# Tail of the second GNN layer: residual kept in the output and added by accumulating DMA, clip before the transpose, upper product folded into the PSUM group

A Trainium2 kernel in raw Bass, reviewed for correctness before it was run.

## The reference

~~~python
import numpy as np
import jax
import jax.numpy as jnp
def _softmax(x, axis=-1):
    return jax.nn.softmax(x, axis=axis)
def _gelu(x):
    return jax.nn.gelu(x, approximate=True)
def _silu(x):
    return jax.nn.silu(x)
def _sigmoid(x):
    return jax.nn.sigmoid(x)
def _layernorm(x, axis=-1, eps=1e-05):
    m = jnp.mean(x, axis=axis, keepdims=True)
    v = jnp.var(x, axis=axis, keepdims=True)
    return (x - m) / jnp.sqrt(v + eps)
def _scatter_add(tgt, idx, src, axis=0):
    return tgt.at[idx].add(src)
def _segment_sum(src, seg, n):
    return jax.ops.segment_sum(src, seg, n)
kernel_name = 'mk_gnn_preln_d2_gnn_r8_f81a59'
def setup_inputs(seed: int=0):
    np.random.seed(seed)
    _w = jnp.asarray
    def _rec_inputs():
        import jax
        import jax.numpy as jnp
        _gk = jax.random.key(seed)
        x = -0.0002117 + 1 * jax.random.normal(jax.random.fold_in(_gk, 1), (6250, 256), jnp.float32)
        src = jax.random.randint(jax.random.fold_in(_gk, 2), (100000,), 0, 6250, jnp.int32)
        dst = jax.random.randint(jax.random.fold_in(_gk, 3), (100000,), 0, 6250, jnp.int32)
        _o = jnp.argsort(dst, stable=True)
        src = src[_o]
        dst = dst[_o]
        edge_attr_256 = 4.59472e-05 + 1.00006 * jax.random.normal(jax.random.fold_in(_gk, 13), (100000, 256), jnp.float32)
        return (x, src, dst, edge_attr_256)
    x, src, dst, edge_attr_256 = _rec_inputs()
    def _L0_gnn_setup():
        import jax, jax.numpy as jnp
        import numpy as np
        N, E, B, D, H = (12500, 312500, 64, 256, 8)
        DH = D // H
        key = jax.random.key(seed)
        ks = jax.random.split(key, 16)
        p = lambda k, shape: jax.random.normal(k, shape, dtype=jnp.float32) * 0.02
        return {'x': jax.random.normal(ks[0], (N, D), dtype=jnp.float32), 'edge_index': jax.random.randint(ks[1], (2, E), 0, N, dtype=jnp.int64), 'edge_attr': jax.random.normal(ks[2], (E, D), dtype=jnp.float32), 'u': jax.random.normal(ks[3], (B, D), dtype=jnp.float32), 'batch': jnp.sort(jax.random.randint(ks[4], (N,), 0, B, dtype=jnp.int64)), 'Wq': p(ks[5], (D, D)), 'bq': jnp.zeros((D,), jnp.float32), 'Wk': p(ks[6], (D, D)), 'bk': jnp.zeros((D,), jnp.float32), 'Wv': p(ks[7], (D, D)), 'bv': jnp.zeros((D,), jnp.float32), 'Wo': p(ks[8], (D, D)), 'bo': jnp.zeros((D,), jnp.float32), 'W1': p(ks[9], (D, 3 * D)), 'b1': jnp.zeros((D,), jnp.float32), 'W2': p(ks[10], (D, D)), 'b2': jnp.zeros((D,), jnp.float32)}
    _L0_gnn_all = _L0_gnn_setup()
    _L0_gnn_in = {k: v for k, v in _L0_gnn_all.items() if k in ('u', 'Wq', 'bq', 'Wk', 'bk', 'Wv', 'bv', 'Wo', 'bo', 'W1', 'b1', 'W2', 'b2')}
    del _L0_gnn_all
    def _L1_gnn_setup():
        import jax, jax.numpy as jnp
        import numpy as np
        N_NODES = 6250
        N_EDGES = 100000
        D = 256
        key = jax.random.key(seed)
        ks = jax.random.split(key, 10)
        h = jax.random.normal(ks[0], (N_NODES, D), dtype=jnp.float32)
        W1 = jax.random.normal(ks[1], (D, D), dtype=jnp.float32) * (1.0 / np.sqrt(D))
        b1 = jax.random.normal(ks[2], (D,), dtype=jnp.float32) * 0.01
        Wn = jax.random.normal(ks[3], (2 * D, D), dtype=jnp.float32) * (1.0 / np.sqrt(2 * D))
        bn = jax.random.normal(ks[4], (D,), dtype=jnp.float32) * 0.01
        w_param = jax.random.uniform(ks[5], (D,), dtype=jnp.float32) - 1.0
        b_param = jax.random.uniform(ks[6], (D,), dtype=jnp.float32) - 10.0
        src = jax.random.randint(ks[7], (N_EDGES,), 0, N_NODES, dtype=jnp.int64)
        dst = jax.random.randint(ks[8], (N_EDGES,), 0, N_NODES, dtype=jnp.int64)
        return {'h': h, 'W1': W1, 'b1': b1, 'Wn': Wn, 'bn': bn, 'w_param': w_param, 'b_param': b_param, 'src': src, 'dst': dst, 'num_nodes': N_NODES}
    _L1_gnn_all = _L1_gnn_setup()
    _L1_gnn_in = {k: v for k, v in _L1_gnn_all.items() if k in ('W1', 'b1', 'Wn', 'bn', 'w_param', 'b_param')}
    del _L1_gnn_all
    return {'x': x, 'src': src, 'dst': dst, 'edge_attr_256': edge_attr_256, 'L0_gnn_u': _L0_gnn_in['u'], 'L0_gnn_Wq': _L0_gnn_in['Wq'], 'L0_gnn_bq': _L0_gnn_in['bq'], 'L0_gnn_Wk': _L0_gnn_in['Wk'], 'L0_gnn_bk': _L0_gnn_in['bk'], 'L0_gnn_Wv': _L0_gnn_in['Wv'], 'L0_gnn_bv': _L0_gnn_in['bv'], 'L0_gnn_Wo': _L0_gnn_in['Wo'], 'L0_gnn_bo': _L0_gnn_in['bo'], 'L0_gnn_W1': _L0_gnn_in['W1'], 'L0_gnn_b1': _L0_gnn_in['b1'], 'L0_gnn_W2': _L0_gnn_in['W2'], 'L0_gnn_b2': _L0_gnn_in['b2'], 'L1_gnn_W1': _L1_gnn_in['W1'], 'L1_gnn_b1': _L1_gnn_in['b1'], 'L1_gnn_Wn': _L1_gnn_in['Wn'], 'L1_gnn_bn': _L1_gnn_in['bn'], 'L1_gnn_w_param': _L1_gnn_in['w_param'], 'L1_gnn_b_param': _L1_gnn_in['b_param']}
def reference(x, src, dst, edge_attr_256, L0_gnn_u, L0_gnn_Wq, L0_gnn_bq, L0_gnn_Wk, L0_gnn_bk, L0_gnn_Wv, L0_gnn_bv, L0_gnn_Wo, L0_gnn_bo, L0_gnn_W1, L0_gnn_b1, L0_gnn_W2, L0_gnn_b2, L1_gnn_W1, L1_gnn_b1, L1_gnn_Wn, L1_gnn_bn, L1_gnn_w_param, L1_gnn_b_param):
    import jax
    import jax.numpy as jnp
    def _L0_gnn_ref(x, edge_index, edge_attr, u, batch, Wq, bq, Wk, bk, Wv, bv, Wo, bo, W1, b1, W2, b2):
        import jax, jax.numpy as jnp
        import numpy as np
        N, E, B, D, H = (12500, 312500, 64, 256, 8)
        DH = D // H
        n = x.shape[0]
        row = edge_index[0]
        agg = jnp.zeros_like(x).at[row].add(edge_attr)
        uu = u[batch]
        q = (x @ Wq.T + bq).reshape(n, H, DH)
        k = (uu @ Wk.T + bk).reshape(n, H, DH)
        v = (uu @ Wv.T + bv).reshape(n, H, DH)
        scores = jnp.sum(q * k, axis=-1, keepdims=True) / jnp.sqrt(jnp.asarray(DH, x.dtype))
        w = jax.nn.softmax(scores, axis=-1)
        attn = (w * v).reshape(n, D)
        x_with_cond = attn @ Wo.T + bo
        h = jnp.concatenate([x, agg, x_with_cond], axis=1)
        h = jax.nn.relu(h @ W1.T + b1)
        return h @ W2.T + b2
    def _L1_gnn_ref(h, W1, b1, Wn, bn, w_param, b_param, src, dst, num_nodes):
        import jax, jax.numpy as jnp
        import numpy as np
        N_NODES = 6250
        N_EDGES = 100000
        D = 256
        h_in = h
        ht = jax.nn.relu(h @ W1 + b1)
        w = jnp.exp(w_param)
        msg = jax.nn.sigmoid(w * ht[src] + b_param)
        fsum = jax.ops.segment_sum(msg, dst, num_segments=num_nodes)
        s = jnp.clip(fsum, 1e-06, 0.9999999)
        c = (jnp.log(s / (1.0 - s)) - b_param) / w
        bundle = jnp.concatenate([ht, c], axis=1) @ Wn + bn
        norm = jnp.maximum(jnp.linalg.norm(bundle, axis=1, keepdims=True), 1e-12)
        out = jax.nn.relu(bundle / norm)
        return h_in + out
    edge_index = jnp.stack([src, dst])
    batch0 = jnp.zeros((6250,), jnp.int32)
    h = jnp.maximum(_layernorm(x, axis=-1), 0.0)
    x = x + _L0_gnn_ref(h, edge_index, edge_attr_256, L0_gnn_u, batch0, L0_gnn_Wq, L0_gnn_bq, L0_gnn_Wk, L0_gnn_bk, L0_gnn_Wv, L0_gnn_bv, L0_gnn_Wo, L0_gnn_bo, L0_gnn_W1, L0_gnn_b1, L0_gnn_W2, L0_gnn_b2)
    h = jnp.maximum(_layernorm(x, axis=-1), 0.0)
    x = x + _L1_gnn_ref(h, L1_gnn_W1, L1_gnn_b1, L1_gnn_Wn, L1_gnn_bn, L1_gnn_w_param, L1_gnn_b_param, src, dst, 6250)
    return x
_drawn_inputs = setup_inputs
def setup_inputs(seed=0):
    import zlib
    import numpy as np
    out = dict(_drawn_inputs(seed))
    spreads = {'L0_gnn_bq': (0.0, 0.1),
     'L0_gnn_bk': (0.0, 0.1),
     'L0_gnn_bv': (0.0, 0.8),
     'L0_gnn_bo': (0.0, 2.0),
     'L0_gnn_b1': (0.0, 1.202),
     'L0_gnn_b2': (0.0, 0.1)}
    factors = {'L0_gnn_u': 8.0,
     'L0_gnn_Wv': 8.0,
     'L0_gnn_Wo': 8.0,
     'L1_gnn_W1': 64.0,
     'L1_gnn_b1': 64.0,
     'L1_gnn_bn': 64.0,
     'L1_gnn_w_param': 55.837,
     'L1_gnn_b_param': 64.0,
     'L1_gnn_Wn': 5.9}
    for name, (base, spread) in spreads.items():
        noise = np.random.default_rng([zlib.crc32(name.encode()), seed]).standard_normal(out[name].shape)
        drawn = base * np.exp(spread * noise) if base else spread * noise
        out[name] = jnp.asarray(drawn.astype(out[name].dtype))
    for name, factor in factors.items():
        out[name] = (out[name] * factor).astype(out[name].dtype)
    return out
~~~

## The kernel before

This version passed the check below.

Parts that the change does not touch are left out, as marked.

~~~python
import itertools
from contextlib import ExitStack
import concourse.bass as bass
from concourse import mybir
F32, F16 = mybir.dt.float32, mybir.dt.float16
I32, I16 = mybir.dt.int32, mybir.dt.int16
ALU = mybir.AluOpType
ACT = mybir.ActivationFunctionType
AX = mybir.AxisListType.X
P = 128
N, E, D = 6250, 100000, 256
HEADS = 8
DH = D // HEADS
KD = D // P
WIN = 256
NW = -(-N // WIN)
CH = KD * WIN
NBLK = 2 * NW
SW = 128
NWS = -(-N // SW)
GROUPS = 5
SPREAD = 1
G1 = GROUPS - SPREAD
SORTS = G1 + GROUPS
EG = E // GROUPS
KP = 125
COLS = EG // KP
TILES = -(-EG // P)
TAILS = NWS - 1
JT = TILES + TAILS
JW = -(-JT // 4) * 4
LOADS = 8
NLOC = 160
BOTH = NLOC + TILES
TREST = TILES - P
TURN = 512 - P
RING = 64
SLOTS, TB = 5, 4
BEATS = -(-TILES // TB)
OHS = 12
QUAD = 4
SEGS = 7
WSEG = NWS // SEGS
BATCH = 4
BATCHES = COLS // BATCH
COLUMN_OPS = 4
COUNT_ATOM = SEGS
CC_ATOM = COUNT_ATOM + 3
PLACE_ATOM = CC_ATOM + 5
PRE_ATOM = PLACE_ATOM + 13
PW = 3
PRES = -(-NWS // PW)
TREE_ATOM = PRE_ATOM + PRES
SPLIT_ATOM = TREE_ATOM + 8
RANK_ATOMS = SPLIT_ATOM + 4
FINAL_ATOM = RANK_ATOMS + BATCHES * COLUMN_OPS + 5
TURN_ATOM = FINAL_ATOM + 5
BIAS_ATOM = FINAL_ATOM + 9
ATOMS = FINAL_ATOM + 13
LAG = 5
LAST_STEP = 146
CHB = 5
CBODIES = NW // CHB
LASTS = NW - CHB
OUT_LAG = 9
BSCALE = 2.0 ** -12
BMAX = 2.0 ** 65
EPS = 1e-5
FMAX = 3.4028234663852886e38
EB = 4
EB = 4
EBLK = EB * P
EBLKS = -(-SPREAD * EG // EBLK)
ELAST = (SPREAD * EG - (EBLKS - 1) * EBLK) // EB
EARLY = 16
ETILES = EB * EBLKS
COPIES = 4
AROWS = NBLK * P
FSLOTS = 4
PIECES = 8
FILLS = (4, 7, 7, 7)
PIECE = AROWS // P * D // PIECES
ESLOTS = 4
MSLOTS = 6
QSLOTS = 3
XLOADS = 16 * CBODIES
WBLOCK = 6
FIRST = WBLOCK + 1
STATS = 3
CSTEP = (EBLKS - FIRST) // (NW + 2)
# ... lines 91 to 93 left out
TAIL = N - (NBLK - 2) * P
VECS = ["bq", "bk", "bv", "bo", "b1", "lb1", "wp", "bp"]
# ... lines 96 to 104 left out
        self.mark(ins)
        self.sync()
def gnn_program(nc, a, out):
    ctx = ExitStack()
    with ctx:
        def sb(name, shape, dt=F32):
            return ctx.enter_context(nc.sbuf_tensor(name, shape, dt))
        def sem(name):
            return ctx.enter_context(nc.semaphore(name))
        y0_dram = nc.dram_tensor("y0_scratch", (NW, P, CH), F32).ap()
        aggc_dram = [nc.dram_tensor(f"agg_copy{r}", (AROWS, D), F32).ap() for r in range(COPIES)]
        pre_dram = nc.dram_tensor("pre_scratch", (NW, P, CH), F32).ap()
        h2t_dram = nc.dram_tensor("turned_scratch", (NW, P, CH), F32).ap()
        brow_dram = nc.dram_tensor("column_starts", (2, NWS * COLS), F16).ap()
        q_dram = nc.dram_tensor("ht_product", (NW, P, CH), F32).ap()
        g_dram = nc.dram_tensor("g_table", (NBLK * P, D), F32).ap()
        g_chunks = g_dram.rearrange("(c j p) f -> c p j f", p=P, j=2)
        agg = sb("agg", [P, NW * CH])
        store = sb("store", [P, (NW + 2 * CHB) * CH])
        oh = sb("oh", [P, CHB * CH])
        dist = sb("dist", [P, 2 * CH])
        msk = sb("msk", [P, NWS * COLS], F16)
# ... lines 127 to 187 left out
        bank = [ctx.enter_context(nc.psum_tensor(f"bank{i}", [P, 512], F32)) for i in range(8)]
# ... lines 189 to 260 left out
        VT, QK, Y, M = range(1, 5)
# ... lines 262 to 283 left out
        s_fa, s_ft, s_fe = sem("s_foldadd"), sem("s_foldtr"), sem("s_foldout")
        s_xl = [sem(f"s_xl{q}") for q in range(CHB)]
        s_xs = [sem(f"s_xstat{q}") for q in range(STATS)]
        s_xb, s_p1, s_t1, s_r, s_p2, s_x1, s_bn = (sem(n) for n in
                                                  ("s_xb", "s_p1", "s_t1", "s_r", "s_p2", "s_x1", "s_bn"))
        s_yl = [sem(f"s_yl{q}") for q in range(CHB)]
        s_ys = [sem(f"s_ys{q}") for q in range(CHB)]
        s_gs = [sem(f"s_gs{q}") for q in range(CHB)]
        s_h2, s_y0, s_t2, s_h2T, s_p3, s_ht, s_hr2, s_arg, s_gc = (sem(n) for n in
            ("s_h2", "s_y0", "s_t2", "s_h2T", "s_p3", "s_ht", "s_htrelu", "s_argument", "s_gc"))
        s_cl, s_lnd, s_c, s_bm, s_bd, s_sqd = (sem(n) for n in
            ("s_cl", "s_lnd", "s_c", "s_bm", "s_bd", "s_sqd"))
        s_nv, s_nq, s_nr = sem("s_nv"), sem("s_nq"), sem("s_nr")
        s_fl = [sem(f"s_y0load{i}") for i in range(CBODIES)]
        s_fs = sem("s_resultstore")
        s_o, s_fy, s_bn0, s_v4 = (sem(n) for n in ("s_o", "s_fy", "s_bn0", "s_v4"))
        s_o2, s_fy2 = sem("s_relu2"), sem("s_result2")
        s_bs = sem("s_bundlesum")
        s_hl, s_qp, s_qo, s_qs = sem("s_turnedload"), sem("s_upperproduct"), sem("s_upperout"), sem("s_upperstore")
        s_hr = sem("s_htagainrelu")
        s_hs, TURNED = s_yl, 16 * CBODIES
        s_bc, ROWS = s_w3, 64 + 48
        s_wbc, EXPROW = s_we, 2
        s_wnr = sem("s_wnrows")
        s_lw1w, SCALED = s_wnr, 2
        CONSTS = 10
        def job_weight(a):
# ... lines 311 to 319 left out
        WORK = list(itertools.accumulate((job_weight(a) for a in range(ATOMS)), initial=0.0))
# ... lines 321 to 324 left out
        HEADED = spread_over([0.95 if t < TAILS else 1.37 for t in range(LAST_STEP)])
        PLAIN = spread_over([1.0] * LAST_STEP)
        BLOCKS = spread_over([1.0] * FIRST + [0.76] * NW + [2.0] * (EBLKS - 2 - FIRST - NW)) + [range(0)] * 2
        HEADED += [range(0)] * (TILES - LAST_STEP)
        PLAIN += [range(0)] * (TILES - LAST_STEP)
        STAGES = (range(0, G1), range(G1, SORTS))
# ... lines 331 to 343 left out
        ORDER = [job for stage in range(2) for g, t in steps(stage) for job in jobs_at(stage, g, t)]
        NTH = {job: n for n, job in enumerate(ORDER)}
# ... lines 346 to 350 left out
        UPPER_STEPS = [(g, t) for g in STAGES[1][:-1] for t in (49, 51, 55, 57, 61, 63, 67, 69, 146, 148, 152, 154)]
        UPPER_STEPS += [(STAGES[1][-1], 2 + 12 * i + d) for i in range(NW - len(UPPER_STEPS) // 4) for d in (0, 2, 6, 8)]
        UPPER_PART = {at: divmod(i, 4) for i, at in enumerate(UPPER_STEPS)}
        UPPER_STORES = {}
# ... lines 355 to 357 left out
        UPPER_QUAD = {}
# ... lines 359 to 373 left out
        def copy_of(t):
            return t % 2 if t < EARLY else t % COPIES
        def nth_on_copy(t):
            return sum(copy_of(i) == copy_of(t) for i in range(t))
        def loads_before(q):
            return 16 * len(range(q, EBLKS, ESLOTS))
        def rows_of(b):
            return P if b + 1 < EBLKS else ELAST
        def chunk_of(b):
            return (b - FIRST) // CSTEP if b >= FIRST and (b - FIRST) % CSTEP == 0 and (b - FIRST) // CSTEP < NW else None
        def after_chunk(b):
            return chunk_of(b - 1) if b else None
        def stats_end(i):
            return (CHB * i + CHB - 1) // 2
        block = ctx.enter_context(nc.Block())
        K = slice(0, KP)
        @block.sync
        def _(sp):
            whole = (EBLKS - 1) * EBLK
            sp.dma_start(raw_src[0:EBLKS - 1, :], a["src"][0:whole].rearrange("(r f) -> r f", r=EBLKS - 1)).then_inc(s_src, 16)
            sp.dma_start(raw_src[EBLKS - 1:EBLKS, 0:ELAST * EB], a["src"][whole:SPREAD * EG].unsqueeze(0)).then_inc(s_src, 16)
            def edge_load(b):
# ... lines 396 to 406 left out
            for n, name in enumerate(VECS):
                sp.dma_start(vrow[2 * n:2 * n + 2, :], a[name].rearrange("(k p) -> k p", k=2)).then_inc(s_vec, 16)
            def x_rows(n, to, sem_of):
                at = to.rearrange("p (j f) -> p j f", j=2)
                if n == NW - 1:
                    sp.dma_start(at[0:TAIL, 0, :], a["x"][N - TAIL:N, :]).then_inc(sem_of, 16)
                else:
                    sp.dma_start(at, a["x"][n * WIN:(n + 1) * WIN, :].rearrange("(j p) f -> p j f", p=P)).then_inc(sem_of, 16)
            def x_stat(n):
                if n >= STATS:
                    sp.wait_ge(s_bn0, n - STATS + 1)
                x_rows(n, slot2k(xstat, n % STATS), s_xs[n % STATS])
            for n in range(STATS):
                x_stat(n)
            sp.dma_start(lw1[:, :, :], a["lw1"].rearrange("(k p) f -> p k f", p=P)).then_inc(s_w3, 16)
            sp.dma_start(wn[:, :, :], a["wn"].rearrange("(k p) f -> p k f", p=P)).then_inc(s_w3, 16)
            sp.dma_start(b2bc[:, :], a["b2"].partition_broadcast(P)).then_inc(s_w3, 16)
            sp.dma_start(bnbc[:, :], a["bn"].partition_broadcast(P)).then_inc(s_w3, 16)
# ... lines 425 to 435 left out
            def pre_store(n):
                sp.wait_ge(s_pv, 2 + n + 1)
                sp.dma_start(pre_dram[n], pre[:, n * CH:(n + 1) * CH]).then_inc(s_ps, 16)
            for b in range(EBLKS):
                if b == starts_block:
# ... lines 441 to 465 left out
            def x_chunk(n):
                q = n % CHB
                if n >= CHB:
                    sp.wait_ge(s_x1, n - CHB + 1)
                sp.dma_start(pre[:, n * CH:(n + 1) * CH], pre_dram[n]).then_inc(s_yl[q], 16)
                x_rows(n, slot2k(ring, n % CHB), s_xl[n % CHB])
            for n in range(NW):
                if n == CHB:
                    for row, name in ((w_row, "wp"), (lb1_row, "lb1"), (bp_row, "bp")):
                        sp.dma_start(row, a[name].partition_broadcast(P)).then_inc(s_bc, 16)
                x_chunk(n)
            def y0_store(n):
                sp.wait_ge(s_y0, n + 1)
                sp.dma_start(y0_dram[n], agg[:, n * CH:(n + 1) * CH]).then_inc(s_ys[n % CHB], 16)
            def turned_store(n):
                sp.wait_ge(s_h2T, n + 1)
                sp.dma_start(h2t_dram[n], slot2k(oh, n % CHB)).then_inc(s_hs[n % CHB], 16)
            def g_store(n):
                sp.wait_ge(s_gc, n + 1)
                sp.dma_start(g_chunks[n], slot2k(ring, CHB + n % CHB).rearrange("p (j f) -> p j f", j=2)).then_inc(s_gs[n % CHB], 16)
            for n in range(NW + 3):
                if n < NW:
                    y0_store(n)
# ... lines 489 to 491 left out
            for q in range(CHB):
                sp.wait_ge(s_hs[q], TURNED + 16 * CBODIES)
            sp.wait_ge(s_p3, NW)
            def upper_load(n):
# ... lines 496 to 507 left out
                        upper_load(UPPER_PART[g, t][0] + 1)
                    if PLACE_ATOM + 3 in atoms_at(1, g, t):
                        column_starts(g + 1)
            for at, n in UPPER_STORES.items():
                if at[0] == SORTS:
                    upper_store(n)
            upper_store(NW - 1)
            sp.wait_ge(s_mm, len(ORDER))
            sp.wait_ge(s_qs, 16 * NW)
            def result(n):
                if n < LASTS:
                    sp.wait_ge(s_fy, n + 1)
                else:
                    sp.wait_ge(s_fy2, n - LASTS + 1)
                at = pre[:, n * CH:(n + 1) * CH].rearrange("p (j f) -> p j f", j=2)
                if n == NW - 1:
                    sp.dma_start(out[N - TAIL:N, :], at[0:TAIL, 0, :]).then_inc(s_fs, 16)
                else:
                    sp.dma_start(out[n * WIN:(n + 1) * WIN, :].rearrange("(j p) f -> p j f", p=P), at).then_inc(s_fs, 16)
            for n in range(NW):
                q = n % CHB
                sp.wait_ge(s_bm, n + 1)
                if n >= CHB:
                    sp.wait_ge(s_bd, n - CHB + 3)
                sp.dma_start(slot2k(ring, CHB + q), q_dram[n]).then_inc(s_xl[q], 16)
                sp.dma_start(pre[:, n * CH:(n + 1) * CH], y0_dram[n]).then_inc(s_fl[n // CHB], 16)
                if n >= 2 * CHB + 4:
                    result(n - 2 * CHB - 4)
            for n in range(NW - 2 * CHB - 4, NW):
                result(n)
            sp.wait_ge(s_fs, 16 * NW)
        @block.gpsimd
        def _(gp):
            gp.memset(zeros, 0.0).then_inc(s_zt, 1)
            gp.iota(rows0[0:KP, :], pattern=[[0, G1], [1, COLS]], base=0, channel_multiplier=COLS).then_inc(s_gi, 1)
            gp.iota(dec_a[:, :], pattern=[[1, 2 * P]], base=0, channel_multiplier=0).then_inc(s_gi, 1)
            gp.iota(dec_b[:, 0:2], pattern=[[P, 2]], base=0, channel_multiplier=1).then_inc(s_gi, 1)
            gp.memset(ones[:, :], 1.0).then_inc(s_gi, 1)
            gp.memset(zr[:, :], 0.0).then_inc(s_gi, 1)
            gp.wait_ge(s_gi, 5)
            gp.affine_select(out=tri[:, :], in_=ones[:, :], compare_op=ALU.is_gt, fill=0.0, base=0,
                             pattern=[[1, P]], channel_multiplier=-1).then_inc(s_gi, 1)
            gp.affine_select(out=ident[:, :], in_=ones[:, :], compare_op=ALU.is_equal, fill=0.0, base=0,
                             pattern=[[1, P]], channel_multiplier=-1).then_inc(s_gi, 1)
            gp.memset(pick16[:, :], 0.0).then_inc(s_gi, 1)
# ... lines 553 to 573 left out
            gp.wait_ge(s_ps, 16 * NW)
            def fold_piece(to, by, n):
                into, off = (aggc_dram[r].rearrange("(p c) f -> p (c f)", p=P)[:, n * PIECE:(n + 1) * PIECE] for r in (to, by))
                gp.dma_start(into, off, accum_op=ALU.add).then_inc(s_fa, 16)
# ... lines 578 to 600 left out
            def clear(n):
                gp.wait_ge(s_ys[n % CHB], 16 * (n // CHB) + 16)
                gp.memset(agg[:, n * CH:(n + 1) * CH], 0.0).then_inc(s_z2, 1)
            for n in range(NW):
                gp.wait_ge(s_h2, n + 1)
                at = agg[:, n * CH:(n + 1) * CH]
                gp.tensor_tensor(at, at, slot2k(ring, n % CHB), ALU.add).then_inc(s_y0, 1)
                if n >= 4:
                    clear(n - 4)
            for n in range(NW - 4, NW):
                clear(n)
            for q in range(CHB):
                gp.wait_ge(s_gs[q], 16 * CBODIES)
            for g in range(G1, SORTS):
                gathers(g_dram[:, :], g)
            for n in range(LASTS):
                if n % CHB == 0:
                    gp.wait_ge(s_fl[n // CHB], 16 * CHB)
                gp.wait_ge(s_o, n + 1)
                at = pre[:, n * CH:(n + 1) * CH]
                gp.tensor_tensor(at, at, agg[:, n * CH:(n + 1) * CH], ALU.add).then_inc(s_fy, 1)
        @block.scalar
        def _(act):
            act.wait_ge(s_zt, 1)
            for r in range(2):
                act.dma_start(aggc_dram[r].rearrange("(p c e) f -> p c (e f)", p=P, c=5),
                              zeros.unsqueeze(1).to_broadcast([P, 5, 10 * D])).then_inc(s_zf[r], 16)
            act.dma_start(wk_raw, a["wk"].rearrange("(k p) f -> p k f", p=P)).then_inc(s_w, 16)
            act.dma_start(wv_raw, a["wv"].rearrange("(k p) f -> p k f", p=P)).then_inc(s_w, 16)
            act.dma_start(u_bc, a["u"][0, :].partition_broadcast(P)).then_inc(s_w, 16)
# ... lines 631 to 637 left out
            def weights_ready():
                for n, (dst, src) in enumerate(((w1aT, pt[0]), (w1bT, pt[2]), (w1cT, pt[3]), (w2T, pt[2]), (woT, pt[0]))):
                    act.wait_ge(s_wt, n + 1)
                    act.copy(dst[:, 0:CH] if n in (0, 2, 4) else dst[:, :], src[:, :]).then_inc(s_wtc, 1)
                act.wait_ge(s_attv, VC)
                act.activation(wexp[:, :], vcol[:, 2 * VECS.index("wp"):2 * VECS.index("wp") + 2], ACT.Exp).then_inc(s_we, 1)
# ... lines 644 to 647 left out
            def norm_relu(n):
                act.wait_ge(s_xl[n % CHB], 16 * (n // CHB) + 16)
                act.wait_ge(s_ln, n // CHB + 1)
                xq = slot2k(ring, n % CHB)
# ... lines 652 to 656 left out
            def h_out(n):
                act.wait_ge(s_tp, n + CHB + 1)
                act.copy(slot2k(ring, CHB + n % 2), pt[0][:, :]).then_inc(s_hT, 1)
            def pre_out(n):
                if n == 0:
# ... lines 662 to 707 left out
            def onehots(q):
                act.wait_ge(s_abs, q + 1)
                for n in range(QUAD * q, min(QUAD * q + QUAD, len(ORDER))):
                    if n >= OHS:
                        act.wait_ge(s_mm, n - OHS + 1)
                    act.activation(ohv[:, n % OHS, :], distv[:, n % (2 * QUAD), :], ACT.Relu, bias=1.0, scale=-1.0).then_inc(s_oh, 1)
            def ht_again(n):
                act.wait_ge(s_p3, NW + n + 1)
# ... lines 716 to 740 left out
            def fold_out(n):
                act.wait_ge(s_ft, n + 1)
                act.copy(agg[:, n * CH:(n + 1) * CH], (pA, pB)[n % 2][:, :]).then_inc(s_fe, 1)
            act.wait_ge(s_rank, G1 + 1)
            act.wait_ge(s_fa, 16 * 2 * PIECES)
            for n in range(FSLOTS):
                fold_load(n)
            for n in range(NW + 2):
# ... lines 749 to 755 left out
                act.wait_ge(s_t1, n + 1)
                act.activation(slot2k(ring, CHB + n % CHB), pre[:, n * CH:(n + 1) * CH], ACT.Relu).then_inc(s_r, 1)
                if n % CHB == 1 and n > CHB:
                    spread_out(CBODIES + n // CHB - 1)
# ... lines 760 to 762 left out
            def norm_relu2(n):
                act.wait_ge(s_ln, CBODIES + n // CHB + 1)
                if n >= CHB:
                    act.wait_ge(s_t2, n - CHB + 1)
# ... lines 767 to 781 left out
            def messages(n):
                act.wait_ge(s_arg, n + 1)
                if n >= CHB:
                    act.wait_ge(s_gs[n % CHB], 16 * (n // CHB))
                act.activation(slot2k(ring, CHB + n % CHB), pre[:, n * CH:(n + 1) * CH], ACT.Sigmoid).then_inc(s_gc, 1)
            for n in range(NW):
                if n + 3 < NW:
                    norm_relu2(n + 3)
                ht_relu(n)
                if n:
                    messages(n - 1)
            messages(NW - 1)
            for q in range(CHB):
                act.wait_ge(s_hs[q], TURNED + 16 * CBODIES)
            stage_onehots(JOBS1 // QUAD, -(-len(ORDER) // QUAD))
            def logs(n):
                act.wait_ge(s_v4, n + 1)
                t, u = slot2k(ring, n % CHB), slot2k(oh, n % CHB)
                act.activation(u, t, ACT.Ln, bias=1.0, scale=-1.0).then_inc(s_cl, 1)
                act.wait_ge(s_cl, n + 1)
                act.activation(t, t, ACT.Ln).then_inc(s_lnd, 1)
            def squares(n):
                act.wait_ge(s_bd, n + 3)
                if n >= 2:
                    act.wait_ge(s_sqd, n - 1)
                for j in range(2):
                    k = n * 2 + j
                    r = act.activation(slot2k(dist, n % 2)[:, j * D:(j + 1) * D], agg[:, k * D:(k + 1) * D], ACT.Square,
                                       scale=BSCALE, accum_out=ss[:, k:k + 1])
                r.then_inc(s_sqd, 1)
            def norms(i):
# ... lines 813 to 823 left out
            norms(CBODIES - 1)
            act.wait_ge(s_nr, CBODIES)
            for n in range(LASTS, NW):
                for j in range(2):
                    at = agg[:, n * CH + j * D:n * CH + (j + 1) * D]
                    r = act.activation(at, at, ACT.Relu, scale=rstd[:, 2 * n + j:2 * n + j + 1])
                r.then_inc(s_o2, 1)
        @block.vector
        def _(dve):
# ... lines 833 to 868 left out
            def weights_ready():
                dve.wait_ge(s_attp, VT)
                dve.tensor_copy(vcol[:, :], pR[:, 0:2 * len(VECS)]).then_inc(s_attv, 1)
                dve.wait_ge(s_attv, VC)
                dve.wait_ge(s_w, 16 * 7)
# ... lines 874 to 895 left out
                dve.wait_ge(s_attp, M)
                dve.tensor_copy(m9[:, :], pt[2][0:HEADS + 1, 0:D]).then_inc(s_attv, 1)
                dve.wait_ge(s_we, 1)
                pc.do(dve.reciprocal(rwexp[:, :], wexp[:, :]))
# ... lines 900 to 923 left out
            def rank_atom(sig, chain, n):
# ... lines 925 to 941 left out
                elif n == CC_ATOM + 2:
                    ts(diag, ident[0:NWS, 0:NWS], colend[:, COLS - 1:COLS], None, ALU.mult).then_inc(s_cnt, 1)
                elif n == CC_ATOM + 3:
                    do(dve.tensor_tensor(colstart, colend, colcnt, ALU.subtract))
# ... lines 946 to 1022 left out
            def final_atom(sig, n):
# ... lines 1024 to 1044 left out
                elif n == 4:
                    dve.wait_ge(s_code, 2 * sig + 1)
                    base = (SPREAD + sig) * EG if sig < G1 else 0
                    ts(idx_all[:, sig % 2 * TILES:(sig % 2 + 1) * TILES], codei[:, :], float(base - KEY0), float(base),
                       ALU.add, ALU.max).then_inc(s_dec, 1)
                    dve.wait_ge(s_code, 2 * sig + 2)
                    ts(nodes, node16i, float(KEY0), None, ALU.subtract).then_inc(s_node, 1)
# ... lines 1052 to 1068 left out
            def add_job(g, p):
# ... lines 1070 to 1081 left out
                if n:
                    dve.wait_ge(s_acc, n)
                dve.tensor_tensor(to, pt[n % TB][:, 0:D], to, ALU.add).wait_op(s_mm, n + 1, "sem-ge").then_inc(s_acc, 1)
            def tiles(stage):
                for g, t in steps(stage):
# ... lines 1087 to 1113 left out
            def stats(n):
                dve.wait_ge(s_xs[n % STATS], 16 * (n // STATS) + 16)
                for j in range(2):
                    r = dve.bn_stats(st[:, 2 * n + j, :], slot2k(xstat, n % STATS)[:, j * D:(j + 1) * D])
                r.then_inc(s_bn0, 1)
            def scores(n):
                dve.wait_ge(s_sc, n + 1)
                if n >= 2:
                    dve.wait_ge(s_a1, n - 1 + 2)
                at = w9[0:HEADS, n % 2, :]
                ts(at, pt[0][0:HEADS, 0:WIN], float(DH) ** -0.5, sbias[0:HEADS, :], ALU.mult, ALU.add).then_inc(s_scv, 1)
                dve.wait_ge(s_scv, n + 2)
                dve.tensor_tensor(at, at, at, ALU.subtract).then_inc(s_d, 1)
# ... lines 1127 to 1135 left out
            for b in range(EBLKS):
# ... lines 1137 to 1156 left out
                for i in range(CBODIES):
                    if stats_end(i) == b:
                        dve.wait_ge(s_bn0, CHB * (i + 1))
                        ln_sums(ln_batch(i))
                    elif stats_end(i) + 1 == b:
# ... lines 1162 to 1168 left out
            def add_sums(n):
                dve.wait_ge(s_p1, n + 1)
                dve.wait_ge(s_yl[n % CHB], 16 * (n // CHB) + 16)
                pc_ = pre[:, n * CH:(n + 1) * CH]
                dve.tensor_tensor(pc_, pt[n % 2][:, :], pc_, ALU.add).then_inc(s_t1, 1)
            dve.wait_ge(s_acc, JOBS1)
            for n in range(4):
                fold_in(n)
            add_sums(0)
            for n in range(NW):
# ... lines 1179 to 1189 left out
                x2 = xq.rearrange("p (j f) -> p j f", j=2)
                dve.wait_ge(s_xl[q], XLOADS + 16 * (n // CHB) + 16)
                dve.tensor_tensor(x2, x2, b2bc[:, :].unsqueeze(1).to_broadcast([P, 2, D]), ALU.add).then_inc(s_xb, 1)
                dve.wait_ge(s_xb, n + 1)
                dve.wait_ge(s_p2, n + 1)
                dve.tensor_tensor(agg[:, n * CH:(n + 1) * CH], pt[2 + n % 2][:, :], xq, ALU.add).then_inc(s_x1, 1)
                dve.wait_ge(s_x1, n + 1)
                for k in range(2 * n, 2 * n + 2):
# ... lines 1198 to 1206 left out
            def h2_out(n):
                dve.wait_ge(s_t2, n + 1)
                if n >= CHB:
                    dve.wait_ge(s_hs[n % CHB], TURNED + 16 * (n // CHB))
                dve.tensor_copy(slot2k(oh, n % CHB), pt[n % 2][:, :]).then_inc(s_h2T, 1)
            def halves(t):
                return t.rearrange("p (j f) -> p j f", j=2)
# ... lines 1214 to 1231 left out
            arguments(NW - 1)
            for q in range(CHB):
                dve.wait_ge(s_hs[q], TURNED + 16 * CBODIES)
            dve.wait_ge(s_z2, NW)
            tiles(1)
            for k in range(KD):
                r = ts(wn[:, KD + k, :], wn[:, KD + k, :], rwexp[:, k:k + 1], None, ALU.mult)
            r.then_inc(s_wnr, 1)
            dve.wait_ge(s_acc, len(ORDER))
            def ratio(n):
                q = n % CHB
                dve.wait_ge(s_bm, n + 1)
                dve.wait_ge(s_ft, NW + n + 1)
                ts(slot2k(ring, q), sums_at[q][:, :], 1e-6, 0.9999999, ALU.max, ALU.min).then_inc(s_v4, 1)
            def unsigmoid(n):
                q = n % CHB
                dve.wait_ge(s_lnd, n + 1)
                for m in range(KD):
                    h, u = (t[:, m * WIN:(m + 1) * WIN] for t in (slot2k(ring, q), slot2k(oh, q)))
                    r = dve.scalar_tensor_tensor(out=h, in0=h, scalar=vec("bp", m), in1=u, op0=ALU.subtract, op1=ALU.subtract)
                r.then_inc(s_c, 1)
            def bundle(n):
                dve.wait_ge(s_bm, n + CHB + 1)
                dve.wait_ge(s_xl[n % CHB], 2 * XLOADS + 16 * (n // CHB) + 16)
                dve.tensor_tensor(agg[:, n * CH:(n + 1) * CH], pt[n % CHB % 2][:, :], slot2k(ring, CHB + n % CHB),
                                  ALU.add).then_inc(s_bs, 1)
                dve.wait_ge(s_bs, n + 1)
                ts(agg[:, n * CH:(n + 1) * CH], agg[:, n * CH:(n + 1) * CH], BMAX, -BMAX, ALU.min, ALU.max).then_inc(s_bd, 1)
            def norm_in(i):
                dve.wait_ge(s_sqd, CHB * (i + 1))
                at = slice(i * 2 * CHB, (i + 1) * 2 * CHB)
                pc.mark(ts(within[:, at], ss[:, at], FMAX * BSCALE ** 2, None, ALU.is_le))
                ts(var[:, at], ss[:, at], (1e-12 * BSCALE) ** 2, None, ALU.max).then_inc(s_nv, 1)
            def norm_out(i):
                dve.wait_ge(s_nq, i + 1)
                at = slice(i * 2 * CHB, (i + 1) * 2 * CHB)
                pc.do(dve.reciprocal(var[:, at], var[:, at]))
                dve.scalar_tensor_tensor(out=rstd[:, at], in0=var[:, at], scalar=BSCALE, in1=within[:, at], op0=ALU.mult, op1=ALU.mult).then_inc(s_nr, 1)
            def positive(n):
                dve.wait_ge(s_nr, n // CHB + 1)
                for k in (2 * n, 2 * n + 1):
                    at = agg[:, k * D:(k + 1) * D]
                    r = ts(at, at, rstd[:, k:k + 1], 0.0, ALU.mult, ALU.max)
                r.then_inc(s_o, 1)
            ratio(0)
            ratio(1)
            for n in range(NW):
                if n + 2 < NW:
                    ratio(n + 2)
                unsigmoid(n)
                if n:
                    bundle(n - 1)
                if n > CHB and n % CHB == 1:
                    norm_in(n // CHB - 1)
                elif n > CHB and n % CHB == 3:
                    norm_out(n // CHB - 1)
                if n >= OUT_LAG:
                    positive(n - OUT_LAG)
            bundle(NW - 1)
            for n in range(NW - OUT_LAG, LASTS):
                positive(n)
            norm_in(CBODIES - 1)
            norm_out(CBODIES - 1)
            dve.wait_ge(s_fl[CBODIES - 1], 16 * CHB)
            for n in range(LASTS, NW):
                dve.wait_ge(s_o2, n - LASTS + 1)
                at = pre[:, n * CH:(n + 1) * CH]
                dve.tensor_tensor(at, at, agg[:, n * CH:(n + 1) * CH], ALU.add).then_inc(s_fy2, 1)
        @block.tensor
        def _(pe):
            for s, n in ((s_tp, CHB), (s_scv, 1), (s_a1, 2),
                         (s_pv, 2), (s_bm, CHB), (s_bd, 2)):
                pe.sem_inc(s, n)
            def mm(o, l, r, start, stop, skip=False):
                return pe.matmul(o, l, r, start=start, stop=stop, skip_group_check=skip)
            pe.wait_ge(s_gi, CONSTS)
            pe.wait_ge(s_rows, 1)
            for j in range(EB):
                r = pe.transpose(pS[:, j * EBLKS:(j + 1) * EBLKS],
                                 src_rows[0:EBLKS, :].rearrange("r (p j) -> r j p", j=EB)[:, j, :], ident[0:EBLKS, 0:EBLKS])
            r.then_inc(s_srct, 1)
            def weights_ready():
                if CC_ATOM + 3 < BLOCKS[WBLOCK].start:
                    pe.wait_ge(s_start, 1)
                pe.wait_ge(s_pfd, len(range(PRE_ATOM, min(BLOCKS[WBLOCK].start, TREE_ATOM))))
                pe.wait_ge(s_vec, 16 * len(VECS))
                nv = 2 * len(VECS)
                pe.transpose(pR[:, 0:nv], vrow[:, :], ident[0:nv, 0:nv]).then_inc(s_attp, 1)
                pe.wait_ge(s_w, 16 * 7)
                for n, (w, c0, p) in enumerate(((w1_raw, 0, pt[0]), (w1_raw, 2, pt[2]), (w1_raw, 4, pt[3]), (w2_raw, 0, pt[2]),
# ... lines 1322 to 1353 left out
            def rank_sums(sig):
                pe.wait_ge(s_cnt, sig + 1)
                mm(pR[0:NWS, 0:1], tri[0:NWS, 0:NWS], colend[:, COLS - 1:COLS], True, True)
                mm(pR[:, 64:64 + NWS], ones[0:NWS, :], diag, True, True).then_inc(s_pre, 1)
            def led(sig, a):
                return a if sig == 0 and a == BLOCKS[WBLOCK].start else a - 1
# ... lines 1360 to 1367 left out
            def rank_offsets(sig):
                pe.wait_ge(s_w2, sig + 1)
                job_windows(True).then_inc(s_offr, 1)
            def job_windows(alone):
                for j in range(2):
# ... lines 1373 to 1376 left out
            def turn_nodes(sig):
                pe.wait_ge(s_node, 2 * sig + 1)
                pe.transpose(pS[:, TURN:TURN + P], nodes[:, 0:P], ident[:, :])
                pe.transpose(pR[0:TREST, TURN:TURN + P], nodes[:, P:TILES], ident[:, :]).then_inc(s_turn, 1)
            def job_biases(sig):
                pe.wait_ge(s_pick, sig + 1)
                pe.wait_ge(s_node, 2 * sig + 2)
                mm(pR[:, 128:128 + JT], turned[:, 0, :], pick[:, 0, :], True, False, True)
                mm(pR[:, 128:128 + JT], turned[0:TREST, 1, :], pick[0:TREST, 1, :], False, False, True)
                job_windows(False).then_inc(s_nl, 1)
            def open_slots(sig):
                pe.wait_ge(s_pfd, (sig + 1) * PRES)
# ... lines 1389 to 1391 left out
            def close_slots():
                mm(pS[:, 0:BOTH], zr[:, 0:P], zr[:, :], False, True, True).then_inc(s_scat, 1)
            def columns(sig, batch):
                at = sig * BATCHES + batch
# ... lines 1396 to 1518 left out
            def sum_job(g, p):
# ... lines 1520 to 1526 left out
                if n >= TB:
                    pe.wait_ge(s_acc, n - TB + 1)
                mm(pt[n % TB][:, 0:D], ohv[:, n % OHS, :], store[:, bass.ds(slot, D)], True, True
                   ).wait_op(s_oh, n + 1, "sem-ge").then_inc(s_mm, 1)
# ... lines 1531 to 1546 left out
            def fold_transpose(n):
# ... lines 1548 to 1550 left out
                for j in range(2):
                    for k in range(KD):
                        r = pe.transpose((pA, pB)[n % 2][:, k * WIN + j * P:k * WIN + (j + 1) * P],
                                         agg[:, n * CH + j * D + k * P:n * CH + j * D + (k + 1) * P], ident[:, :])
                r.then_inc(s_ft, 1)
            def sums_product(n):
                pe.wait_ge(s_fe, n + 1)
# ... lines 1558 to 1563 left out
                r.then_inc(s_p1, 1)
            pe.wait_ge(s_acc, JOBS1)
            fold_transpose(0)
            fold_transpose(1)
# ... lines 1568 to 1601 left out
            h2_transpose(0)
            h2_transpose(1)
            pe.wait_ge(s_lw1w, SCALED)
            for n in range(NW):
                ht_product(n)
                if n + 2 < NW:
                    h2_transpose(n + 2)
            pe.wait_ge(s_ht, NW)
            tiles(1)
            pe.wait_ge(s_acc, len(ORDER))
            def sums_transpose(n):
                if n >= CHB:
                    pe.wait_ge(s_v4, n - CHB + 1)
                for j in range(2):
                    for k in range(KD):
                        r = pe.transpose(sums_at[n % CHB][:, k * WIN + j * P:k * WIN + (j + 1) * P],
                                         agg[:, n * CH + j * D + k * P:n * CH + j * D + (k + 1) * P], ident[:, :])
                r.then_inc(s_ft, 1)
            def bundle_product(n):
                q, b = n % CHB, n % CHB % 2
                pe.wait_ge(s_c, n + 1)
                pe.wait_ge(s_bd, n + 1 + (q == 0))
                for j in range(2):
                    for k in range(KD):
                        at = k * WIN + j * P
                        r = mm(pt[b][:, j * D:(j + 1) * D], slot2k(ring, q)[:, at:at + P], wn[:, KD + k, :], k == 0, k == KD - 1)
                r.then_inc(s_bm, 1)
            pe.wait_ge(s_wnr, SCALED + 1)
            for n in range(CHB - 2):
                sums_transpose(n)
            for n in range(NW):
                if n + CHB - 2 < NW:
                    sums_transpose(n + CHB - 2)
                bundle_product(n)
_IN = {"x": "x", "src": "src", "dst": "dst", "edge_attr": "edge_attr_256", "u": "L0_gnn_u", "wq": "L0_gnn_Wq",
# ... lines 1637 to 1640 left out
def kernel(**inputs):
# ... lines 1642 to 1646 left out
    for short, name in _IN.items():
        v = np.ascontiguousarray(inputs[name])
        arrays[f"in_{short}"] = v
        args[short] = nc.dram_tensor(f"in_{short}", v.shape, mybir.dt.from_np(v.dtype), kind="ExternalInput").ap()
    out = nc.dram_tensor("out_0", (N, D), F32, kind="ExternalOutput").ap()
# ... lines 1652 to 1654 left out
~~~

## The change

The change shortens the last phase of the kernel. The first layer's result goes straight into `out`, and GpSimd later adds the normalised bundle onto it with accumulating DMAs, so the scratch tensor, its reload and the final adds disappear. The segment sums are clipped in place in `agg` before they are transposed, so ScalarE can take both logarithms directly from PSUM. The stored upper half of the bundle product enters the PSUM accumulation through an identity matmul, which leaves VectorE only the clamp.

~~~diff
--- before.py
+++ after.py
@@ -110,9 +110,8 @@
         def sb(name, shape, dt=F32):
             return ctx.enter_context(nc.sbuf_tensor(name, shape, dt))
         def sem(name):
             return ctx.enter_context(nc.semaphore(name))
-        y0_dram = nc.dram_tensor("y0_scratch", (NW, P, CH), F32).ap()
         aggc_dram = [nc.dram_tensor(f"agg_copy{r}", (AROWS, D), F32).ap() for r in range(COPIES)]
         pre_dram = nc.dram_tensor("pre_scratch", (NW, P, CH), F32).ap()
         h2t_dram = nc.dram_tensor("turned_scratch", (NW, P, CH), F32).ap()
         brow_dram = nc.dram_tensor("column_starts", (2, NWS * COLS), F16).ap()
@@ -293,13 +292,11 @@
             ("s_h2", "s_y0", "s_t2", "s_h2T", "s_p3", "s_ht", "s_htrelu", "s_argument", "s_gc"))
         s_cl, s_lnd, s_c, s_bm, s_bd, s_sqd = (sem(n) for n in
             ("s_cl", "s_lnd", "s_c", "s_bm", "s_bd", "s_sqd"))
         s_nv, s_nq, s_nr = sem("s_nv"), sem("s_nq"), sem("s_nr")
-        s_fl = [sem(f"s_y0load{i}") for i in range(CBODIES)]
-        s_fs = sem("s_resultstore")
-        s_o, s_fy, s_bn0, s_v4 = (sem(n) for n in ("s_o", "s_fy", "s_bn0", "s_v4"))
-        s_o2, s_fy2 = sem("s_relu2"), sem("s_result2")
-        s_bs = sem("s_bundlesum")
+        s_fs = sem("s_resultadd")
+        s_o, s_bn0, s_v4 = (sem(n) for n in ("s_o", "s_bn0", "s_clip"))
+        s_o2 = sem("s_relu2")
         s_hl, s_qp, s_qo, s_qs = sem("s_turnedload"), sem("s_upperproduct"), sem("s_upperout"), sem("s_upperstore")
         s_hr = sem("s_htagainrelu")
         s_hs, TURNED = s_yl, 16 * CBODIES
         s_bc, ROWS = s_w3, 64 + 48
@@ -382,8 +379,12 @@
         def chunk_of(b):
             return (b - FIRST) // CSTEP if b >= FIRST and (b - FIRST) % CSTEP == 0 and (b - FIRST) // CSTEP < NW else None
         def after_chunk(b):
             return chunk_of(b - 1) if b else None
+        def out_rows(n, at):
+            if n == NW - 1:
+                return out[N - TAIL:N, :], at[0:TAIL, 0, :]
+            return out[n * WIN:(n + 1) * WIN, :].rearrange("(j p) f -> p j f", p=P), at
         def stats_end(i):
             return (CHB * i + CHB - 1) // 2
         block = ctx.enter_context(nc.Block())
         K = slice(0, KP)
@@ -475,9 +476,11 @@
                         sp.dma_start(row, a[name].partition_broadcast(P)).then_inc(s_bc, 16)
                 x_chunk(n)
             def y0_store(n):
                 sp.wait_ge(s_y0, n + 1)
-                sp.dma_start(y0_dram[n], agg[:, n * CH:(n + 1) * CH]).then_inc(s_ys[n % CHB], 16)
+                at = agg[:, n * CH:(n + 1) * CH].rearrange("p (j f) -> p j f", j=2)
+                to, rows = out_rows(n, at)
+                sp.dma_start(to, rows).then_inc(s_ys[n % CHB], 16)
             def turned_store(n):
                 sp.wait_ge(s_h2T, n + 1)
                 sp.dma_start(h2t_dram[n], slot2k(oh, n % CHB)).then_inc(s_hs[n % CHB], 16)
             def g_store(n):
@@ -513,30 +516,12 @@
                     upper_store(n)
             upper_store(NW - 1)
             sp.wait_ge(s_mm, len(ORDER))
             sp.wait_ge(s_qs, 16 * NW)
-            def result(n):
-                if n < LASTS:
-                    sp.wait_ge(s_fy, n + 1)
-                else:
-                    sp.wait_ge(s_fy2, n - LASTS + 1)
-                at = pre[:, n * CH:(n + 1) * CH].rearrange("p (j f) -> p j f", j=2)
-                if n == NW - 1:
-                    sp.dma_start(out[N - TAIL:N, :], at[0:TAIL, 0, :]).then_inc(s_fs, 16)
-                else:
-                    sp.dma_start(out[n * WIN:(n + 1) * WIN, :].rearrange("(j p) f -> p j f", p=P), at).then_inc(s_fs, 16)
             for n in range(NW):
                 q = n % CHB
                 sp.wait_ge(s_bm, n + 1)
-                if n >= CHB:
-                    sp.wait_ge(s_bd, n - CHB + 3)
                 sp.dma_start(slot2k(ring, CHB + q), q_dram[n]).then_inc(s_xl[q], 16)
-                sp.dma_start(pre[:, n * CH:(n + 1) * CH], y0_dram[n]).then_inc(s_fl[n // CHB], 16)
-                if n >= 2 * CHB + 4:
-                    result(n - 2 * CHB - 4)
-            for n in range(NW - 2 * CHB - 4, NW):
-                result(n)
-            sp.wait_ge(s_fs, 16 * NW)
         @block.gpsimd
         def _(gp):
             gp.memset(zeros, 0.0).then_inc(s_zt, 1)
             gp.iota(rows0[0:KP, :], pattern=[[0, G1], [1, COLS]], base=0, channel_multiplier=COLS).then_inc(s_gi, 1)
@@ -612,14 +597,16 @@
             for q in range(CHB):
                 gp.wait_ge(s_gs[q], 16 * CBODIES)
             for g in range(G1, SORTS):
                 gathers(g_dram[:, :], g)
-            for n in range(LASTS):
-                if n % CHB == 0:
-                    gp.wait_ge(s_fl[n // CHB], 16 * CHB)
-                gp.wait_ge(s_o, n + 1)
-                at = pre[:, n * CH:(n + 1) * CH]
-                gp.tensor_tensor(at, at, agg[:, n * CH:(n + 1) * CH], ALU.add).then_inc(s_fy, 1)
+            for n in range(NW):
+                if n < LASTS:
+                    gp.wait_ge(s_o, n + 1)
+                else:
+                    gp.wait_ge(s_o2, n - LASTS + 1)
+                to, rows = out_rows(n, agg[:, n * CH:(n + 1) * CH].rearrange("p (j f) -> p j f", j=2))
+                gp.dma_start(to, rows, accum_op=ALU.add).then_inc(s_fs, 16)
+            gp.wait_ge(s_fs, 16 * NW)
         @block.scalar
         def _(act):
             act.wait_ge(s_zt, 1)
             for r in range(2):
@@ -794,13 +781,13 @@
             for q in range(CHB):
                 act.wait_ge(s_hs[q], TURNED + 16 * CBODIES)
             stage_onehots(JOBS1 // QUAD, -(-len(ORDER) // QUAD))
             def logs(n):
-                act.wait_ge(s_v4, n + 1)
-                t, u = slot2k(ring, n % CHB), slot2k(oh, n % CHB)
-                act.activation(u, t, ACT.Ln, bias=1.0, scale=-1.0).then_inc(s_cl, 1)
-                act.wait_ge(s_cl, n + 1)
-                act.activation(t, t, ACT.Ln).then_inc(s_lnd, 1)
+                q = n % CHB
+                act.wait_ge(s_ft, NW + n + 1)
+                act.wait_ge(s_bm, n + 1)
+                act.activation(slot2k(oh, q), sums_at[q][:, :], ACT.Ln, bias=1.0, scale=-1.0).then_inc(s_cl, 1)
+                act.activation(slot2k(ring, q), sums_at[q][:, :], ACT.Ln).then_inc(s_lnd, 1)
             def squares(n):
                 act.wait_ge(s_bd, n + 3)
                 if n >= 2:
                     act.wait_ge(s_sqd, n - 1)
@@ -1237,27 +1224,22 @@
             for k in range(KD):
                 r = ts(wn[:, KD + k, :], wn[:, KD + k, :], rwexp[:, k:k + 1], None, ALU.mult)
             r.then_inc(s_wnr, 1)
             dve.wait_ge(s_acc, len(ORDER))
-            def ratio(n):
-                q = n % CHB
-                dve.wait_ge(s_bm, n + 1)
-                dve.wait_ge(s_ft, NW + n + 1)
-                ts(slot2k(ring, q), sums_at[q][:, :], 1e-6, 0.9999999, ALU.max, ALU.min).then_inc(s_v4, 1)
+            def clip(n):
+                at = agg[:, n * CH:(n + 1) * CH]
+                ts(at, at, 1e-6, 0.9999999, ALU.max, ALU.min).then_inc(s_v4, 1)
             def unsigmoid(n):
                 q = n % CHB
+                dve.wait_ge(s_cl, n + 1)
                 dve.wait_ge(s_lnd, n + 1)
                 for m in range(KD):
                     h, u = (t[:, m * WIN:(m + 1) * WIN] for t in (slot2k(ring, q), slot2k(oh, q)))
                     r = dve.scalar_tensor_tensor(out=h, in0=h, scalar=vec("bp", m), in1=u, op0=ALU.subtract, op1=ALU.subtract)
                 r.then_inc(s_c, 1)
             def bundle(n):
                 dve.wait_ge(s_bm, n + CHB + 1)
-                dve.wait_ge(s_xl[n % CHB], 2 * XLOADS + 16 * (n // CHB) + 16)
-                dve.tensor_tensor(agg[:, n * CH:(n + 1) * CH], pt[n % CHB % 2][:, :], slot2k(ring, CHB + n % CHB),
-                                  ALU.add).then_inc(s_bs, 1)
-                dve.wait_ge(s_bs, n + 1)
-                ts(agg[:, n * CH:(n + 1) * CH], agg[:, n * CH:(n + 1) * CH], BMAX, -BMAX, ALU.min, ALU.max).then_inc(s_bd, 1)
+                ts(agg[:, n * CH:(n + 1) * CH], pt[n % CHB % 2][:, :], BMAX, -BMAX, ALU.min, ALU.max).then_inc(s_bd, 1)
             def norm_in(i):
                 dve.wait_ge(s_sqd, CHB * (i + 1))
                 at = slice(i * 2 * CHB, (i + 1) * 2 * CHB)
                 pc.mark(ts(within[:, at], ss[:, at], FMAX * BSCALE ** 2, None, ALU.is_le))
@@ -1272,13 +1254,13 @@
                 for k in (2 * n, 2 * n + 1):
                     at = agg[:, k * D:(k + 1) * D]
                     r = ts(at, at, rstd[:, k:k + 1], 0.0, ALU.mult, ALU.max)
                 r.then_inc(s_o, 1)
-            ratio(0)
-            ratio(1)
+            for n in range(CHB):
+                clip(n)
             for n in range(NW):
-                if n + 2 < NW:
-                    ratio(n + 2)
+                if n + CHB < NW:
+                    clip(n + CHB)
                 unsigmoid(n)
                 if n:
                     bundle(n - 1)
                 if n > CHB and n % CHB == 1:
@@ -1291,13 +1273,8 @@
             for n in range(NW - OUT_LAG, LASTS):
                 positive(n)
             norm_in(CBODIES - 1)
             norm_out(CBODIES - 1)
-            dve.wait_ge(s_fl[CBODIES - 1], 16 * CHB)
-            for n in range(LASTS, NW):
-                dve.wait_ge(s_o2, n - LASTS + 1)
-                at = pre[:, n * CH:(n + 1) * CH]
-                dve.tensor_tensor(at, at, agg[:, n * CH:(n + 1) * CH], ALU.add).then_inc(s_fy2, 1)
         @block.tensor
         def _(pe):
             for s, n in ((s_tp, CHB), (s_scv, 1), (s_a1, 2),
                          (s_pv, 2), (s_bm, CHB), (s_bd, 2)):
@@ -1607,12 +1584,12 @@
                 if n + 2 < NW:
                     h2_transpose(n + 2)
             pe.wait_ge(s_ht, NW)
             tiles(1)
-            pe.wait_ge(s_acc, len(ORDER))
             def sums_transpose(n):
+                pe.wait_ge(s_v4, n + 1)
                 if n >= CHB:
-                    pe.wait_ge(s_v4, n - CHB + 1)
+                    pe.wait_ge(s_lnd, n - CHB + 1)
                 for j in range(2):
                     for k in range(KD):
                         r = pe.transpose(sums_at[n % CHB][:, k * WIN + j * P:k * WIN + (j + 1) * P],
                                          agg[:, n * CH + j * D + k * P:n * CH + j * D + (k + 1) * P], ident[:, :])
@@ -1620,12 +1597,15 @@
             def bundle_product(n):
                 q, b = n % CHB, n % CHB % 2
                 pe.wait_ge(s_c, n + 1)
                 pe.wait_ge(s_bd, n + 1 + (q == 0))
+                pe.wait_ge(s_xl[q], 2 * XLOADS + 16 * (n // CHB) + 16)
                 for j in range(2):
+                    to = pt[b][:, j * D:(j + 1) * D]
+                    mm(to, ident[:, :], slot2k(ring, CHB + q)[:, j * D:(j + 1) * D], True, False)
                     for k in range(KD):
                         at = k * WIN + j * P
-                        r = mm(pt[b][:, j * D:(j + 1) * D], slot2k(ring, q)[:, at:at + P], wn[:, KD + k, :], k == 0, k == KD - 1)
+                        r = mm(to, slot2k(ring, q)[:, at:at + P], wn[:, KD + k, :], False, k == KD - 1)
                 r.then_inc(s_bm, 1)
             pe.wait_ge(s_wnr, SCALED + 1)
             for n in range(CHB - 2):
                 sums_transpose(n)
~~~

## The check

The check is the build for the chip, then a run in the instruction-level simulator with its race detector on. The run must end, and the outputs must be finite and agree with the reference within bounds. The ways it can end:

A. it passes
B. a data race: two accesses to the same memory (SBUF, PSUM or DRAM) that nothing orders, a PSUM bank conflict among them
C. a semaphore race: a wait that different increments can meet, or an increment or clear that is not ordered with a wait and can change what the wait sees
D. deadlock or hang: instructions wait on each other for ever, whether the build finds the cycle, the simulator stops, or the run times out
E. NaN or inf turns up in an output or on the way
F. wrong values: finite, but they differ from the reference by more than the check allows
G. a read of memory that was never written or still holds another tile's data, or an access out of bounds
H. the build refuses the kernel: no space, an operand or instruction that the hardware rules do not allow, or a check of the builder such as low-precision accumulation
I. the chip stops the program with an error

## The review, before the run

Constants used below: NW=25, CHB=5, CBODIES=5, LASTS=20, TAIL=106. `s_bm` is preloaded with 5 and `s_bd` with 2.

**`out` in DRAM.**
- `y0_store` writes chunk n and increments `s_ys[n % CHB]`. GpSimd's `clear(n)` waits `16 * (n // CHB) + 16` on it for all 25 chunks, before the gathers and before any accumulate.
- Store and accumulate use the same `out_rows`, so every row accumulated was written first. The last chunk covers [106, 256] on both sides.
- Accumulates touch disjoint rows, so several in flight do not clash. `s_fs` reaches 25*16 = 400, the value GpSimd waits for.
- Their source `agg` is ready after `s_o` (n < 20) or `s_o2` (n-19). Nothing writes those chunks later.

**`agg` clip.**
- `clip(n)` follows `dve.wait_ge(s_acc, len(ORDER))`, so the sums are complete.
- TensorE lost its own `s_acc` wait, but `sums_transpose(n)` waits `s_v4 >= n+1`. That carries the VectorE wait and also frees the banks last used by `sum_job`.
- `bundle(n)` overwrites the chunk only after `s_bm >= n+6`, when TensorE is past both the transpose and product n.

**`sums_at` banks.**
- ScalarE reads after `s_ft >= NW+n+1`.
- TensorE rewrites slot q after `s_lnd >= n-4`, the second log of trip n-5. The first log is covered too: `bundle_product(n-4)` comes earlier in TensorE order and waits on `unsigmoid(n-4)`, which waits on `s_cl`.

**`ring` slots 0–4 and `oh`.**
- ScalarE now writes both after `s_bm >= n+1`, so product n-5 has finished. Its `s_c` wait implies `unsigmoid(n-5)` had read `oh`.
- For the first five trips, `s_ft` carries TensorE's and VectorE's progress through the edge sums, at least what the old VectorE write had.
- The two logs no longer wait on each other, but write different buffers; `unsigmoid` waits on both semaphores.

**`ring` slots 5–9.**
- The reader is now TensorE, so `s_bm >= n+1` alone frees the slot for reload. Dropping the `s_bd` wait is right.
- The product waits `s_xl[q] >= 160 + 16*(n//5) + 16`, VectorE's former value. Loads n and n+5 on one semaphore never overlap.

**`pt[0]`, `pt[1]`.**
- After `bundle(m)`, `s_bd` is m+3. Trip n waits n+1, meaning `bundle(n-2)`.
- When q is 0 the preceding trip used the same bank, and the extra 1 demands `bundle(n-1)`.
- The flags are start on the identity matmul, then False, then stop. The j=0 group closes before j=1 clears the bank's bits. This fits the accumulation rule in the Trainium skill's "PSUM — Partial Sum Buffer".

**Deadlock.**
- Five clips precede the loop and clips wait on nothing. `clip(n)` stands at VectorE trip n-5, while `sums_transpose(n)` already follows product n-4 and hence `unsigmoid(n-4)`.
- `logs(n)` inherits only waits that `ratio(n)` had. The omitted ScalarE loop therefore meets no stricter dependency.
- SP no longer waits directly on VectorE here.

**Numerics.**
- Clipping commutes with transposition.
- An identity matmul spreads a NaN or inf in one row across the 128 rows of its half of the chunk, where the old add kept it in its row. The padding rows of chunk 24 matter here. On the visible code they hold stale finite x rows in a reused ring slot, so q is likely finite.
- The lower product reaches about 1e27, inside fp32, before the `BMAX` clamp.

**Layout and build.** The identity is already used to transpose fp32 data. `q_dram` is in row layout, as the old elementwise add required. Plain accumulating DMAs from GpSimd already exist in `fold_piece`. No visible use of a removed name remains.

Least trust goes to the identity matmul over chunk 24's padding and to the handover of `ring` slots 0–4 to ScalarE, because the code that fills them earlier is left out.

Chances: A 88%, B 4%, C 1%, D 2%, E 1%, F 1%, G 1%, H 2%, I 0%.

Forecast: A

## The result

The version passed the check. It also gave the right result on a Trainium2 chip.

## Which parts matter

Each of these was run through the same check:

- the change without its part at lines 114 to 301 (from `y0_dram = nc.dram_tensor("y0_scratch", (NW, P, CH), F32).ap()`) of the kernel before: passed the check

## Why

The version passed the check and gave the right result on the chip. The one ablation kept the old declarations of `y0_dram`, `s_fl` and the other retired semaphores. It also passed, so removing those declarations carries no load. The rest follows from reading the waits. No version with a wait removed was run.

**Residual in `out`.** An accumulating DMA reads its destination and writes it later, so the plain store must land first. `clear(n)` waits `gp.wait_ge(s_ys[n % CHB], 16 * (n // CHB) + 16)`. The two clear loops cover chunks 0–24, and both precede the gathers and the accumulates on GpSimd. Store and accumulate take rows from the same `out_rows`, so every accumulated row was written. The accumulates name disjoint rows and need no order among themselves. Had `clear` stopped waiting for the last stores, its memset could have overwritten rows of `agg` that a store was still reading (not run). GpSimd ends on 25 × 16 = 400 counts of `s_fs`.

**Clip in place.** `clip` follows `dve.wait_ge(s_acc, len(ORDER))` on VectorE. TensorE dropped its own such wait, but `pe.wait_ge(s_v4, n + 1)` in `sums_transpose` implies it. VectorE writes chunk n again in `bundle(n)`, which waits `s_bm` at n + 6. With the preload of 5 this means product n is done, and the transposes of chunk n come earlier on TensorE. Five clips stand before the VectorE loop, so the transposes lead without waiting on later VectorE trips.

**Logarithms from PSUM.** Both logs read `sums_at[q]`. Before slot q is rewritten, TensorE waits `s_lnd` at n − 4, the second log of trip n − 5. The first log is covered through `s_c`, because `unsigmoid` waits on `s_cl` as well as `s_lnd`. ScalarE no longer waits between the logs, so waiting on both is the careful form.

**Reuse of `ring` 0–4 and `oh`.** `act.wait_ge(s_bm, n + 1)` means product n − 5 finished. That product waited for `s_c`, so `unsigmoid(n-5)` had also finished reading `oh`. The `s_ft` wait just before it already implies this, because TensorE issues `sums_transpose(n)` after product n − 4 and completes matmuls in program order. The `s_bm` wait states the order directly.

**Upper product in PSUM.** The reader of `ring` 5–9 moved from VectorE to TensorE, so SP's `s_bm` wait alone frees a slot. The old `s_bd` wait is redundant. TensorE took over the wait on `s_xl[q]` at 160 + 16·(n // 5) + 16.

Each half opens with `mm(to, ident[:, :], ..., True, False)`, and the later products use `False`. Had the first lower product kept `k == 0` as its start flag, it would have cleared the written bits and overwritten the upper term (not run). The j = 0 group finishes before j = 1 clears the shared bank's bits, as the Trainium skill's "PSUM — Partial Sum Buffer" requires.

**Bank reuse in `pt`.** After `bundle(m)`, `s_bd` is m + 3. When q is 0 the preceding trip used the same bank, and `(q == 0)` raises the wait to `bundle(n-1)`.

**Not settled.** The fill of the padded rows in chunk 24 and some of the earlier users of `ring` 0–4 are in lines left out. The passes show that they cause no failure, not which line makes them safe.

## On a chip

The chip run gave the right result, which settles the values for that run and inputs. A simulator pass alone would leave open the real timing of the accumulating DMAs. The Trainium skill's "DMA: Bandwidth & Descriptors" says nothing holds the destination bytes between the read and the write, so safety rests on the `s_ys` waits in the code and on the accumulates naming disjoint rows.

## The review in hindsight

The forecast was right. The deciding step was tracing removed waits and the new store-to-accumulate order to surviving waits: TensorE's `s_acc` wait through `s_v4`, SP's `s_bd` wait through `s_bm`, and the store before the accumulate through `clear(n)`. The review also worked out why `s_lnd` alone suffices in `sums_transpose`, using the chain through `s_c` to `s_cl`.

Its closing on `ring` slots 0–4 for the first five trips is an argument by comparison: ScalarE inherits "at least what the old VectorE write had". It names no earlier reader, and some of those lines are left out. The doubt was stated openly, and the result agrees with the argument.

## What to carry to other kernels

When a buffer's reader moves from one engine to another, recount both sides: the wait that fills it must move to the new reader or reach it through another wait, and the wait that frees it must follow the new reader's completion. When a plain store is followed by an accumulating DMA on the same bytes, find the completion wait between them, which may sit in an older helper such as `clear`. When a term is folded into a PSUM group, check that only the first matmul starts it, and that no second group in the same bank and quadrant opens with a start flag, which clears the bank's bits, before it ends.
